# A change to a kernel

A Trainium2 kernel in Tile. Each change is traced through the code before it is run; then its result is given, and at the end why.

## The inputs

The reference program's inputs, by name, type and shape:

~~~text
x: float32 [16, 128, 256]
ctx_1024: float32 [16, 128, 256]
g_xattn: float32 [1]
g_ffn: float32 [1]
L0_xattn_wq: float32 [256, 256]
L0_xattn_bq: float32 [256]
L0_xattn_wk: float32 [256, 256]
L0_xattn_bk: float32 [256]
L0_xattn_wv: float32 [256, 256]
L0_xattn_bv: float32 [256]
L0_xattn_wo: float32 [256, 256]
L0_xattn_bo: float32 [256]
L0_ffn_ln_gamma: float32 [256]
L0_ffn_ln_beta: float32 [256]
L0_ffn_Wr: float32 [8, 256]
L0_ffn_W12: float32 [8, 2048, 256]
L0_ffn_W3: float32 [8, 256, 1024]
~~~

## The kernel

This version passes the check below.

~~~python
from contextlib import ExitStack
import concourse.bass as bass
import concourse.tile as tile
from concourse import mybir
from concourse.masks import make_identity
from concourse._compat import with_exitstack
F32 = mybir.dt.float32
BF16 = mybir.dt.bfloat16
I32 = mybir.dt.int32
AF = mybir.ActivationFunctionType
ALU = mybir.AluOpType
AX = mybir.AxisListType
PSUM = bass.MemoryType.PSUM
PE = mybir.EngineType.PE
ACT = mybir.EngineType.Activation
DVE = mybir.EngineType.DVE
DRAM = bass.MemoryType.DRAM
P = 128
D = 256
DC = D // P
NB = 16
NT = NB * P
GB = 4
NG = NB // GB
GT = GB * P
H = 16
HD = D // H
NS = 4
E = 8
K = 2
FF = 1024
FC = FF // P
CAP = 640
CT = CAP // P
NA = E * CT
NW = CT - 1
BANK = 512
ROW = D + E + 1
LN_EPS = 1e-5
CLAMP = 10000.0
MASKED = -1e30
@with_exitstack
def flamingo_block(
    ctx: ExitStack,
    tc: tile.TileContext,
    x: bass.AP,
    ctxT: bass.AP,
    g_xattn: bass.AP,
    g_ffn: bass.AP,
    wqT: bass.AP,
    bq: bass.AP,
    wkT: bass.AP,
    bk: bass.AP,
    wvT: bass.AP,
    bv: bass.AP,
    woT: bass.AP,
    bo: bass.AP,
    gamma: bass.AP,
    beta: bass.AP,
    wrT: bass.AP,
    w12T: bass.AP,
    w3T: bass.AP,
    out: bass.AP,
):
    nc = tc.nc
    const = ctx.enter_context(tc.tile_pool(name="const", bufs=1))
    dram = ctx.enter_context(tc.tile_pool(name="dram", bufs=1, space=DRAM))
    wpool = ctx.enter_context(tc.tile_pool(name="wpool", bufs=2))
    slot_d = dram.tile([E * CAP + K * NT, ROW], F32, name="slot_d")
    acc_d = dram.tile([NT + P, D], F32, name="acc_d")
    xs = []
    ctxs = []
    def load_group(g):
        xg = const.tile([P, GB, D], F32, name=f"x_{g}")
        nc.sync.dma_start(xg, x[g * GB : (g + 1) * GB].rearrange("b t d -> t b d"))
        xs.append(xg)
        cg = const.tile([P, DC, GT], F32, name=f"ctx_{g}")
        nc.sync.dma_start(
            cg, ctxT[:, g * GT : (g + 1) * GT].rearrange("(c p) t -> p c t", p=P)
        )
        ctxs.append(cg)
    def load_square(src, name):
        t = const.tile([P, DC, D], F32, name=name)
        nc.sync.dma_start(t, src.rearrange("(c p) o -> p c o", p=P))
        return t
    def load_col(src, name):
        t = const.tile([P, DC], F32, name=name)
        with nc.allow_non_contiguous_dma(reason="one bias per partition"):
            nc.scalar.dma_start(t, src.rearrange("(c p) -> p c", p=P))
        return t
    def load_row(src, name, n=D):
        t = const.tile([P, n], F32, name=name)
        nc.scalar.dma_start(t, src.partition_broadcast(P))
        return t
    load_group(0)
    wk_sb = load_square(wkT, "wk_sb")
    wq_sb = load_square(wqT, "wq_sb")
    wv_sb = load_square(wvT, "wv_sb")
    wo_sb = load_square(woT, "wo_sb")
    wr_sb = const.tile([P, DC, E], F32, name="wr_sb")
    nc.sync.dma_start(wr_sb, wrT.rearrange("(c p) e -> p c e", p=P))
    bk_sb = load_col(bk, "bk_sb")
    bq_sb = load_col(bq, "bq_sb")
    bv_sb = load_col(bv, "bv_sb")
    bo_sb = load_row(bo, "bo_sb")
    ga_sb = load_row(gamma, "ga_sb")
    be_sb = load_row(beta, "be_sb")
    gx_sb = load_row(g_xattn, "gx_sb", 1)
    gf_sb = load_row(g_ffn, "gf_sb", 1)
    for g in range(1, NG):
        load_group(g)
    ident = const.tile([P, P], F32, name="ident")
    make_identity(nc, ident)
    ident_b = const.tile([P, P], BF16, name="ident_b")
    nc.vector.tensor_copy(ident_b, ident)
    causal = const.tile([P, 4, P], BF16, name="causal")
    nc.gpsimd.memset(causal, 0.0)
    nc.gpsimd.affine_select(
        out=causal,
        in_=causal,
        compare_op=ALU.is_ge,
        fill=MASKED,
        base=0,
        pattern=[[0, 4], [-1, P]],
        channel_multiplier=1,
    )
    lower = const.tile([P, P], F32, name="lower")
    nc.gpsimd.memset(lower, 1.0)
    nc.gpsimd.affine_select(
        out=lower,
        in_=lower,
        compare_op=ALU.is_gt,
        fill=0.0,
        base=0,
        pattern=[[1, P]],
        channel_multiplier=-1,
    )
    ones = const.tile([P, P], F32, name="ones")
    nc.gpsimd.memset(ones, 1.0)
    iota_i = const.tile([P, E], I32, name="iota_i")
    nc.gpsimd.iota(iota_i, pattern=[[1, E]], base=0, channel_multiplier=0)
    iota_f = const.tile([P, E], F32, name="iota_f")
    nc.vector.tensor_copy(iota_f, iota_i)
    tok_i = const.tile([P, NB], I32, name="tok_i")
    nc.gpsimd.iota(tok_i, pattern=[[P, NB]], base=0, channel_multiplier=1)
    tok_f = const.tile([P, NB], F32, name="tok_f")
    nc.vector.tensor_copy(tok_f, tok_i)
    zrow = const.tile([P, ROW], F32, name="zrow")
    nc.gpsimd.memset(zrow, 0.0)
    nc.vector.tensor_scalar(
        zrow[:, ROW - 1 : ROW], tok_f[:, 0:1], float(NT), None, ALU.add
    )
    nc.sync.dma_start(
        slot_d[0 : E * CAP, :].rearrange("(a p) r -> p a r", p=P),
        zrow.unsqueeze(1).to_broadcast([P, NA, ROW]),
    )
    nc.sync.dma_start(acc_d[NT : NT + P, :], zrow[:, 0:D])
    def load_expert(e):
        w12 = wpool.tile([P, DC, 2 * FF], F32, tag="w12", name=f"w12_{e}")
        for c in range(DC):
            nc.sync.dma_start(w12[:, c, :], w12T[e, c * P : (c + 1) * P, :])
        w3 = wpool.tile([P, FC, D], F32, tag="w3", name=f"w3_{e}")
        nc.sync.dma_start(w3, w3T[e].rearrange("(c p) d -> p c d", p=P))
        return w12, w3
    weights = {0: load_expert(0), 1: load_expert(1)}
    past_i = const.tile([P, K, NB], I32, name="past_i")
    nc.gpsimd.iota(
        past_i, pattern=[[P, K], [K * P, NB]], base=E * CAP + 1, channel_multiplier=1
    )
    past = const.tile([P, K, NB], F32, name="past")
    nc.vector.tensor_copy(past, past_i)
    first = const.tile([P, E], F32, name="first")
    nc.vector.tensor_scalar(first, iota_f, float(CAP), 1.0, ALU.mult, ALU.add)
    rev = const.tile([P, E], F32, name="rev")
    nc.vector.tensor_scalar(rev, iota_f, -1.0, float(E), ALU.mult, ALU.add)
    sofar = const.tile([P, E], F32, name="sofar")
    nc.vector.memset(sofar, 0.0)
    par = const.tile([P, 2], F32, name="par")
    idv = ident.rearrange("p (s a j) -> p s a j", s=NS, a=2)
    for a in range(2):
        nc.vector.tensor_reduce(par[:, a : a + 1], idv[:, :, a, :], AX.XY, ALU.add)
    minus_half = const.tile([P, GB], F32, name="minus_half")
    nc.gpsimd.memset(minus_half, -0.5)
    tgx = const.tile([P, 1], F32, name="tgx")
    nc.scalar.activation(tgx, gx_sb, AF.Tanh)
    tgf = const.tile([P, 1], F32, name="tgf")
    nc.scalar.activation(tgf, gf_sb, AF.Tanh)
    bkp = const.tile([P, DC, 2], F32, name="bkp")
    for a in range(2):
        nc.vector.tensor_scalar(bkp[:, :, a], bk_sb, par[:, a : a + 1], None, ALU.mult)
    bqs = const.tile([P, DC], F32, name="bqs")
    nc.vector.tensor_scalar(bqs, bq_sb, HD**-0.5, None, ALU.mult)
    bvb = const.tile([P, DC, P], F32, name="bvb")
    nc.vector.tensor_copy(bvb, bv_sb.unsqueeze(2).to_broadcast([P, DC, P]))
    bog = const.tile([P, D], F32, name="bog")
    vps = []
    for i in range(2):
        vp = const.tile([P, GB, H, 2 * HD], F32, name=f"vp_{i}")
        nc.gpsimd.memset(vp, 0.0)
        vps.append(vp)
    sel = const.tile([H, DC, NS, 2, HD], F32, name="sel")
    nc.gpsimd.memset(sel, 0.0)
    for oc in range(DC):
        nc.gpsimd.affine_select(
            out=sel[:, oc, :, :, :],
            in_=sel[:, oc, :, :, :],
            compare_op=ALU.not_equal,
            fill=1.0,
            base=-2 * oc,
            pattern=[[-2 * DC, NS], [-1, 2], [0, HD]],
            channel_multiplier=1,
        )
    logits = const.tile([P, NB, E], F32, name="logits")
    ysbs = []
    for i in range(2):
        ysb = const.tile([P, CT, D], F32, name=f"ysb_{i}")
        nc.gpsimd.memset(ysb, 0.0)
        ysbs.append(ysb)
    slot = const.tile([P, K, NB], I32, name="slot")
    width = const.tile([1, E], I32, name="width")
    with tc.tile_pool(name="grp", bufs=2) as grp, tc.tile_pool(
        name="wk", bufs=2
    ) as wk, tc.tile_pool(name="small", bufs=4) as small, tc.tile_pool(
        name="ps_s", bufs=3, space=PSUM
    ) as ps_s, tc.tile_pool(name="ps_m", bufs=2, space=PSUM) as ps_m:
        xns, keos, xnTs, qTs, xn2s = {}, {}, {}, {}, {}
        def unit_k(g, oc):
            xg, cg = xs[g], ctxs[g]
            if oc == 0:
                st = small.tile([P, GB, 6], F32, tag="st", name=f"st_{g}")
                mv = small.tile([P, GB, 2], F32, tag="mv", name=f"mv_{g}")
                for i in range(GB):
                    nc.vector.bn_stats(st[:, i, :], xg[:, i, :])
                    nc.vector.bn_aggr(mv[:, i, :], st[:, i, :])
                ve = small.tile([P, GB], F32, tag="ve", name=f"ve_{g}")
                nc.vector.tensor_scalar(ve, mv[:, :, 1], LN_EPS, None, ALU.add)
                rs = small.tile([P, GB], F32, tag="rs", name=f"rs_{g}")
                nc.gpsimd.tensor_tensor(rs, ve, minus_half, ALU.pow)
                xn = grp.tile([P, GB, D], F32, tag="xn", name=f"xn_{g}", bufs=1)
                for b in range(GB):
                    nc.vector.tensor_scalar(
                        xn[:, b, :],
                        xg[:, b, :],
                        mv[:, b, 0:1],
                        rs[:, b : b + 1],
                        ALU.subtract,
                        ALU.mult,
                    )
                    nc.gpsimd.tensor_tensor(xg[:, b, :], xg[:, b, :], bog, ALU.add)
                xns[g] = xn
                keos[g] = grp.tile([P, DC, GB, 2, P], F32, tag="keo", name=f"keo_{g}")
            pk = ps_m.tile([P, GT], F32, tag="m", name=f"pk_{g}_{oc}")
            for c in range(DC):
                nc.tensor.matmul(
                    pk,
                    lhsT=wk_sb[:, c, oc * P : (oc + 1) * P],
                    rhs=cg[:, c, :],
                    start=(c == 0),
                    stop=(c == DC - 1),
                )
            for a in range(2):
                nc.scalar.activation(
                    keos[g][:, oc, :, a, :],
                    pk.rearrange("p (b t) -> p b t", b=GB),
                    AF.Identity,
                    bias=bkp[:, oc, a : a + 1],
                    scale=par[:, a : a + 1],
                )
        def unit_t(g):
            xnTs[g] = grp.tile([P, DC, GT], F32, tag="xnT", name=f"xnT_{g}", bufs=1)
            for c in range(DC):
                pt = ps_m.tile([P, GT], F32, tag="m", name=f"pt_{g}_{c}")
                for b in range(GB):
                    nc.tensor.transpose(
                        pt[:, b * P : (b + 1) * P],
                        xns[g][:, b, c * P : (c + 1) * P],
                        ident,
                    )
                nc.scalar.copy(xnTs[g][:, c, :], pt)
            qTs[g] = grp.tile([P, DC, GT], F32, tag="qT", name=f"qT_{g}")
        def unit_q(g, oc):
            pq = ps_m.tile([P, GT], F32, tag="m", name=f"pq_{g}_{oc}")
            for c in range(DC):
                nc.tensor.matmul(
                    pq,
                    lhsT=wq_sb[:, c, oc * P : (oc + 1) * P],
                    rhs=xnTs[g][:, c, :],
                    start=(c == 0),
                    stop=(c == DC - 1),
                )
            nc.scalar.activation(
                qTs[g][:, oc, :],
                pq,
                AF.Identity,
                bias=bqs[:, oc : oc + 1],
                scale=HD**-0.5,
            )
        def unit_v(g, bs):
            cg, vp = ctxs[g], vps[g % 2]
            vpv = vp.rearrange("p b (k a) (h d) -> p b k a h d", a=2, h=2)
            for b in bs:
                pv = ps_m.tile([P, D], F32, tag="m", name=f"pv_{g}_{b}")
                for c in range(DC):
                    nc.tensor.matmul(
                        pv,
                        lhsT=cg[:, c, b * P : (b + 1) * P],
                        rhs=wv_sb[:, c, :],
                        start=(c == 0),
                        stop=(c == DC - 1),
                    )
                pvv = pv.rearrange("p (k a d) -> p k a d", a=2, d=HD)
                for a in range(2):
                    nc.scalar.copy(vpv[:, b, :, a, a, :], pvv[:, :, a, :])
        def unit_bias():
            pbv = ps_m.tile([P, D], F32, tag="m", name="pbv")
            for c in range(DC):
                nc.tensor.matmul(
                    pbv,
                    lhsT=bvb[:, c, :],
                    rhs=wo_sb[:, c, :],
                    start=(c == 0),
                    stop=(c == DC - 1),
                )
            nc.vector.tensor_tensor(bog, pbv, bo_sb, ALU.add)
            nc.vector.tensor_scalar(bog, bog, tgx[:, 0:1], None, ALU.mult)
        def scores(t):
            g, b = divmod(t, GB)
            qT, keo = qTs[g], keos[g]
            pss = []
            for q in range(2):
                psc = ps_s.tile([P, 2, 2 * DC, P], F32, tag="s", name=f"ps_{t}_{q}")
                for i in range(2):
                    nc.tensor.matmul(
                        psc[:, i, :, :], lhsT=ident_b, rhs=causal, start=True, stop=False
                    )
                pss.append(psc)
            for oc in range(DC):
                for s in range(NS):
                    rows = slice(32 * s, 32 * s + 32)
                    nc.tensor.matmul(
                        pss[s // 2][:, s % 2, 2 * oc : 2 * oc + 2, :],
                        lhsT=qT[rows, oc, b * P : (b + 1) * P],
                        rhs=keo[rows, oc, b, :, :],
                        start=False,
                        stop=(oc == DC - 1),
                    )
            prs = []
            sm = small.tile([P, 2, 2, 2 * DC], F32, tag="sm", name=f"sm_{t}")
            for q in range(2):
                mx = small.tile([P, 2, 2 * DC], F32, tag="mx", name=f"mx_{t}_{q}")
                nc.vector.tensor_reduce(mx, pss[q], AX.X, ALU.max, negate=True)
                pr = wk.tile([P, 2, 2 * DC, P], F32, tag="pr", name=f"pr_{t}_{q}", bufs=4)
                for i in range(2):
                    for j in range(2 * DC):
                        nc.scalar.activation(
                            pr[:, i, j, :],
                            pss[q][:, i, j, :],
                            AF.Exp,
                            bias=mx[:, i, j : j + 1],
                        )
                nc.vector.tensor_reduce(sm[:, q, :, :], pr, AX.X, ALU.add)
                prs.append(pr)
            rd = small.tile([P, H], F32, tag="rd", name=f"rd_{t}")
            nc.vector.reciprocal(rd, sm.rearrange("p q i j -> p (q i j)"))
            return prs, rd
        def turned(t, q, prs):
            ppt = ps_s.tile([P, 2, 2 * DC, P], F32, tag="s", name=f"pp_{t}_{q}")
            for i in range(2):
                for j in range(2 * DC):
                    nc.tensor.transpose(ppt[:, i, j, :], prs[0][q][:, i, j, :], ident)
            prT = wk.tile([P, 2, 2 * DC, P], F32, tag="prT", name=f"prT_{t}_{q}", bufs=3)
            nc.scalar.copy(prT, ppt)
            return prT
        def weighted(t, prTs, rd):
            g, b = divmod(t, GB)
            vp = vps[g % 2]
            prd = ps_m.tile([H, P], F32, tag="m", name=f"prd_{t}")
            nc.tensor.transpose(prd, rd, ident)
            rdT = wk.tile([H, P], F32, tag="rdT", name=f"rdT_{t}")
            nc.vector.tensor_copy(rdT, prd)
            po = ps_m.tile([P, 2, DC, P], F32, tag="m", name=f"po_{t}")
            for oc in range(DC):
                for a in range(2):
                    for s in range(NS):
                        h = oc * (H // DC) + 2 * s + a
                        nc.tensor.matmul(
                            po[32 * s : 32 * s + 32, 0, oc, :],
                            lhsT=vp[:, b, h, :],
                            rhs=prTs[s // 2][:, s % 2, 2 * oc + a, :],
                            start=(a == 0),
                            stop=(a == 1),
                        )
            return po, rdT
        def divided(t, po, rd):
            for oc in range(DC):
                nc.tensor.matmul(
                    po[:, 1, oc, :],
                    lhsT=sel[:, oc, :, :, :].rearrange("k s a d -> k (s a d)"),
                    rhs=rd,
                    start=True,
                    stop=True,
                )
            rb = wk.tile([P, DC, P], F32, tag="rb", name=f"rb_{t}")
            nc.scalar.copy(rb, po[:, 1, :, :])
            oT = wk.tile([P, DC, P], F32, tag="oT", name=f"oT_{t}")
            nc.vector.tensor_tensor(oT, po[:, 0, :, :], rb, ALU.mult)
            return oT
        def attended(t, oT):
            g, b = divmod(t, GB)
            x1 = xs[g][:, b, :]
            pp = ps_m.tile([P, D], F32, tag="m", name=f"pp_{t}")
            for c in range(DC):
                nc.tensor.matmul(
                    pp,
                    lhsT=oT[:, c, :],
                    rhs=wo_sb[:, c, :],
                    start=(c == 0),
                    stop=(c == DC - 1),
                )
            nc.vector.scalar_tensor_tensor(x1, pp, tgx[:, 0:1], x1, ALU.mult, ALU.add)
            st = small.tile([P, 6], F32, tag="st1", name=f"st1_{t}")
            nc.vector.bn_stats(st, x1)
            mv = small.tile([P, 2], F32, tag="mv1", name=f"mv1_{t}")
            nc.vector.bn_aggr(mv, st)
            ve = small.tile([P, 1], F32, tag="ve1", name=f"ve1_{t}")
            nc.vector.tensor_scalar(
                ve, mv[:, 1:2], 1.0 + LN_EPS, LN_EPS * LN_EPS, ALU.mult, ALU.add
            )
            rs = small.tile([P, 1], F32, tag="rs1", name=f"rs1_{t}")
            nc.gpsimd.tensor_tensor(rs, ve, minus_half[:, 0:1], ALU.pow)
            h2 = wk.tile([P, D], F32, tag="h2", name=f"h2_{t}")
            nc.vector.tensor_scalar(
                h2, x1, mv[:, 0:1], rs[:, 0:1], ALU.subtract, ALU.mult
            )
            if b == 0:
                xn2s[g] = grp.tile([P, GB, ROW], F32, tag="xn2", name=f"xn2_{g}")
                nc.gpsimd.tensor_copy(
                    xn2s[g][:, :, ROW - 1], tok_f[:, g * GB : (g + 1) * GB]
                )
            xn2 = xn2s[g]
            nc.gpsimd.tensor_tensor(h2, h2, ga_sb, ALU.mult)
            normed = nc.gpsimd.tensor_tensor(xn2[:, b, 0:D], h2, be_sb, ALU.add).ins
            if b == GB - 1:
                rows = slice(g * GT, (g + 1) * GT)
                nc.sync.dma_start(
                    acc_d[rows, :].rearrange("(b t) d -> t b d", t=P), xs[g]
                )
            return normed
        def facing(t):
            g, b = divmod(t, GB)
            pxt = ps_m.tile([P, DC, P], F32, tag="m", name=f"pxt_{t}")
            for c in range(DC):
                nc.tensor.transpose(
                    pxt[:, c, :], xn2s[g][:, b, c * P : (c + 1) * P], ident
                )
            x2T = wk.tile([P, DC, P], F32, tag="x2T", name=f"x2T_{t}")
            nc.scalar.copy(x2T, pxt)
            return x2T
        def routed(t, x2T):
            pl = ps_m.tile([P, E], F32, tag="m", name=f"pl_{t}")
            for c in range(DC):
                nc.tensor.matmul(
                    pl,
                    lhsT=x2T[:, c, :],
                    rhs=wr_sb[:, c, :],
                    start=(c == 0),
                    stop=(c == DC - 1),
                )
            nc.vector.tensor_scalar(
                logits[:, t, :], pl, CLAMP, -CLAMP, ALU.min, ALU.max
            )
        def units(g):
            if g == NG:
                return [lambda: None] * 8
            return [
                lambda: unit_k(g, 0),
                lambda: unit_k(g, 1),
                lambda: unit_t(g),
                lambda: unit_q(g, 0),
                lambda: unit_q(g, 1),
                lambda: unit_v(g, (0, 1)),
                lambda: None,
                lambda: unit_v(g, (2, 3)),
            ]
        def chosen(t0, n):
            def rt(name, shape=(P, GB, E)):
                t = small.tile(list(shape), F32, tag=name, name=f"{name}_{t0}", bufs=2)
                return t[:, :, 0:n, :] if len(shape) == 4 else t[:, 0:n]
            def over_e(v):
                return v.unsqueeze(2).to_broadcast([P, n, E])
            revs = rev.unsqueeze(1).to_broadcast([P, n, E])
            lg = logits[:, t0 : t0 + n, :]
            lmax = rt("lmax", (P, GB))
            nc.vector.tensor_reduce(lmax, lg, AX.X, ALU.max)
            z = rt("z")
            nc.vector.tensor_tensor(z, lg, over_e(lmax), ALU.subtract)
            probs = rt("probs")
            nc.scalar.activation(probs, z, AF.Exp)
            oh = rt("oh", (P, K, GB, E))
            mark = rt("mark")
            nc.vector.scalar_tensor_tensor(mark, z, 0.0, revs, ALU.is_equal, ALU.mult)
            top = rt("top", (P, GB))
            nc.vector.tensor_reduce(top, mark, AX.X, ALU.max)
            nc.vector.tensor_tensor(oh[:, 0], mark, over_e(top), ALU.is_equal)
            den = rt("den", (P, GB))
            nc.vector.tensor_reduce(den, probs, AX.X, ALU.add)
            nc.vector.tensor_scalar(den, den, 1e-12, None, ALU.add)
            nc.vector.reciprocal(den, den)
            nc.vector.tensor_tensor(probs, probs, over_e(den), ALU.mult)
            key = rt("key")
            nc.vector.tensor_scalar(key, probs, 0.0, -1e30, ALU.is_equal, ALU.mult)
            nc.vector.tensor_tensor(key, key, z, ALU.add)
            nc.vector.scalar_tensor_tensor(key, oh[:, 0], -1e32, key, ALU.mult, ALU.add)
            nc.vector.tensor_reduce(top, key, AX.X, ALU.max)
            nc.vector.tensor_tensor(mark, key, over_e(top), ALU.is_equal)
            nc.vector.tensor_tensor(mark, mark, revs, ALU.mult)
            nc.vector.tensor_reduce(top, mark, AX.X, ALU.max)
            nc.vector.tensor_tensor(oh[:, 1], mark, over_e(top), ALU.is_equal)
            used = rt("used")
            nc.vector.tensor_tensor(used, oh[:, 0], oh[:, 1], ALU.add)
            return t0, n, rt, probs, oh, used
        def placed(t0, n, rt, probs, oh, used):
            rank = ps_m.tile([P, GB, E], F32, tag="m", name=f"rank_{t0}")[:, 0:n, :]
            nc.tensor.matmul(rank, lhsT=lower, rhs=used, start=True, stop=False)
            for i in range(n):
                prev = sofar if i == 0 else used[:, i - 1, :]
                nc.tensor.matmul(
                    rank[:, i:n, :],
                    lhsT=ones,
                    rhs=prev.unsqueeze(1).to_broadcast([P, n - i, E]),
                    start=False,
                    stop=(i == n - 1),
                )
            place = rt("place")
            nc.vector.tensor_tensor(
                place, rank, first.unsqueeze(1).to_broadcast([P, n, E]), ALU.add
            )
            nc.vector.scalar_tensor_tensor(
                place, rank, float(CAP), place, ALU.is_lt, ALU.mult
            )
            own = rt("own", (P, K, GB, E))
            nc.vector.tensor_tensor(
                own, oh, place.unsqueeze(1).to_broadcast([P, K, n, E]), ALU.mult
            )
            at = small.tile([P, K, GB], F32, tag="at", name=f"at_{t0}")[:, :, 0:n]
            nc.vector.tensor_reduce(at, own, AX.X, ALU.add)
            off = small.tile([P, K, GB], F32, tag="off", name=f"off_{t0}")[:, :, 0:n]
            nc.vector.scalar_tensor_tensor(
                off, at, 0.0, past[:, :, t0 : t0 + n], ALU.is_equal, ALU.mult
            )
            nc.vector.scalar_tensor_tensor(
                slot[:, :, t0 : t0 + n], at, -1.0, off, ALU.add, ALU.add
            )
            nc.vector.scalar_tensor_tensor(
                probs, probs, tgf[:, 0:1], used, ALU.mult, ALU.mult
            )
            g, b = divmod(t0, GB)
            nc.vector.scalar_tensor_tensor(
                xn2s[g][:, b : b + n, D : D + E], place, 0.0, probs, ALU.is_gt, ALU.mult
            )
            sums = small.tile([P, E], F32, tag="sums", name=f"sums_{t0}")
            nc.vector.tensor_reduce(sums, used.rearrange("p n e -> p e n"), AX.X, ALU.add)
            nc.vector.tensor_tensor(sofar, sofar, sums, ALU.add)
        sent = []
        def send(t, k):
            g, b = divmod(t, GB)
            d = nc.gpsimd.indirect_dma_start(
                out=slot_d,
                out_offset=bass.IndirectOffsetOnAxis(ap=slot[:, k, t : t + 1], axis=0),
                in_=xn2s[g][:, b, :],
                in_offset=None,
            ).ins
            for o in sent:
                tc.declare_no_dep(d, o, reason="disjoint rows")
            sent.append(d)
        ROUTES = {5: (0, 4), 9: (4, 4), 13: (8, 4), 15: (12, 2), 16: (14, 1), 17: (15, 1)}
        with tc.manual_schedule(engines={PE}):
            unit_bias()
            todo = units(0)
            for i in range(5):
                todo[i]()
            prs = scores(0)
            todo[5]()
            todo[7]()
            pend, oT, routing = None, None, None
            waiting = []
            for t in range(NB + 2):
                if t % GB == 0 and t < NB:
                    todo = units(t // GB + 1)
                elif t == NB:
                    todo = units(NG)
                one, two = todo[2 * (t % GB) : 2 * (t % GB) + 2]
                if 1 <= t <= NB:
                    oT = divided(t - 1, *pend)
                if t + 1 < NB:
                    nxt = scores(t + 1)
                if t < NB:
                    prTs = [turned(t, 0, prs)]
                if 2 <= t:
                    x2T = facing(t - 2)
                one()
                if routing is not None:
                    placed(*routing)
                    waiting += [
                        (u, k) for u in range(routing[0], sum(routing[0:2])) for k in range(K)
                    ]
                    routing = None
                if t < NB:
                    prTs.append(turned(t, 1, prs))
                if 1 <= t <= NB:
                    normed = attended(t - 1, oT)
                if waiting:
                    with tc.issue_after(normed):
                        for _ in range(min(len(waiting), 3 if t < 14 else 4)):
                            send(*waiting.pop(0))
                if 2 <= t:
                    routed(t - 2, x2T)
                if t in ROUTES:
                    routing = chosen(*ROUTES[t])
                if t < NB:
                    pend = weighted(t, prTs, prs[1])
                two()
                if t + 1 < NB:
                    prs = nxt
            placed(*routing)
            for k in range(K):
                send(routing[0], k)
            assert not waiting
            count = ps_m.tile([P, E], F32, tag="m", name="count")
            nc.tensor.matmul(count, lhsT=ones, rhs=sofar, start=True, stop=True)
            over = small.tile([P, E], F32, name="over", bufs=1)
            nc.vector.tensor_scalar(over, count, float(2 * P), None, ALU.is_gt)
            for j in range(3, CT):
                nc.vector.scalar_tensor_tensor(
                    over, count, float(P * j), over, ALU.is_gt, ALU.add
                )
            nc.vector.tensor_copy(width, over[0:1, :])
    with tc.tile_pool(name="ffn", bufs=2) as ffn, tc.tile_pool(
        name="gat", bufs=3
    ) as gat, tc.tile_pool(
        name="pf_t", bufs=2, space=PSUM
    ) as pf_t, tc.tile_pool(name="pf_g", bufs=1, space=PSUM) as pf_g:
        def fill(e):
            rows = gat.tile([P, CT, ROW], F32, tag="rows", name=f"rows_{e}")
            src = slot_d[e * CAP : (e + 1) * CAP, :].rearrange("(s p) r -> p s r", p=P)
            if e == 0:
                for s in range(CT):
                    q = nc.sync if s % 2 == 0 else nc.scalar
                    d = q.dma_start(rows[:, s, :], src[:, s, :]).ins
                    for o in sent:
                        tc.add_manual_dep(
                            d,
                            o.name,
                            mybir.DependencyInfo(
                                mybir.DependencyClass.Sync, mybir.DependencyReason.DATA
                            ),
                            reason="a slot's row may come from any of these",
                        )
            else:
                nc.sync.dma_start(rows, src)
            tok = gat.tile([P, CT], I32, tag="tok", name=f"tok_{e}")
            nc.gpsimd.tensor_copy(tok, rows[:, :, ROW - 1])
            return rows, tok
        def turned(e, rows):
            bufT = ffn.tile([P, DC, CAP], F32, tag="bufT", name=f"bufT_{e}")
            for s in range(CT):
                pt = pf_t.tile([P, DC, P], F32, tag="t", name=f"pxr_{e}_{s}")
                for c in range(DC):
                    nc.tensor.transpose(
                        pt[:, c, :], rows[:, s, c * P : (c + 1) * P], ident
                    )
                nc.scalar.copy(bufT[:, :, s * P : (s + 1) * P], pt)
            return bufT
        gates, ups, sgs, pys = [], [], [], []
        for i in range(2):
            gates.append(pf_g.tile([P, BANK], F32, name=f"pg_{i}"))
            ups.append(pf_g.tile([P, BANK], F32, name=f"pu_{i}"))
            sgs.append(ffn.tile([P, BANK], F32, name=f"sg_{i}", bufs=1))
            pys.append(pf_g.tile([P, D], F32, name=f"py_{i}"))
        def up(w12, bufT, hT, m):
            n = m * P
            if n <= BANK:
                passes = ((0, n),)
            else:
                passes = ((0, n // 2), (n // 2, n))
            for lo, hi in passes:
                for f in range(FC):
                    pg, pu, sg = gates[f % 2], ups[f % 2], sgs[f % 2]
                    for ps, f0 in ((pg, f * P), (pu, FF + f * P)):
                        for c in range(DC):
                            nc.tensor.matmul(
                                ps[:, 0 : hi - lo],
                                lhsT=w12[:, c, f0 : f0 + P],
                                rhs=bufT[:, c, lo:hi],
                                start=(c == 0),
                                stop=(c == DC - 1),
                            )
                    nc.scalar.activation(sg[:, 0 : hi - lo], pg[:, 0 : hi - lo], AF.Silu)
                    nc.vector.tensor_tensor(
                        hT[:, f, lo:hi], pu[:, 0 : hi - lo], sg[:, 0 : hi - lo], ALU.mult
                    )
        def down(e, w3, hT, rows, left, ysb, s):
            py = pys[s % 2]
            for f in range(FC):
                nc.tensor.matmul(
                    py,
                    lhsT=hT[:, f, s * P : (s + 1) * P],
                    rhs=w3[:, f, :],
                    start=(f == 0),
                    stop=(f == FC - 1),
                )
            weight = rows[:, s, D + e : D + e + 1]
            if left is None:
                nc.vector.tensor_scalar(ysb[:, s, :], py, weight, None, ALU.mult)
            else:
                nc.vector.scalar_tensor_tensor(
                    ysb[:, s, :], py, weight, left[:, s, :], ALU.mult, ALU.add
                )
        def add(tok, ysb, s):
            nc.gpsimd.indirect_dma_start(
                out=acc_d,
                out_offset=bass.IndirectOffsetOnAxis(ap=tok[:, s : s + 1], axis=0),
                in_=ysb[:, s, :],
                in_offset=None,
                compute_op=ALU.add,
            )
        def fetch(tok):
            left = ffn.tile([P, CT, D], F32, name="left", bufs=1)
            for s in range(CT):
                nc.gpsimd.indirect_dma_start(
                    out=left[:, s, :],
                    out_offset=None,
                    in_=acc_d,
                    in_offset=bass.IndirectOffsetOnAxis(ap=tok[:, s : s + 1], axis=0),
                )
            return left
        rows_out = out.rearrange("b t d -> (b t) d")
        def write(tok, ysb, s):
            return nc.gpsimd.indirect_dma_start(
                out=rows_out,
                out_offset=bass.IndirectOffsetOnAxis(ap=tok[:, s : s + 1], axis=0),
                in_=ysb[:, s, :],
                in_offset=None,
                bounds_check=NT - 1,
                oob_is_err=False,
            )
        def load_width(e):
            ap = width[0:1, e : e + 1]
            return {
                PE: nc.tensor.value_load(ap, min_val=0, max_val=NW - 1),
                ACT: nc.scalar.value_load(ap, min_val=0, max_val=NW - 1),
                DVE: nc.vector.value_load(ap, min_val=0, max_val=NW - 1),
            }
        with tc.manual_schedule(engines={PE}):
            nw = load_width(0)
            tc.switch_hint(nw, NW, label="width_0")
            rows, tok = fill(0)
            bufT = turned(0, rows)
            nxt = fill(1)
            left = None
            for e in range(E):
                w12, w3 = weights.pop(e)
                hT = ffn.tile([P, FC, CAP], F32, tag="hT", name=f"hT_{e}")
                ysb = ysbs[e % 2]
                for case in tc.Switch(nw, NW, hint=f"width_{e}"):
                    up(w12, bufT, hT, case + 2)
                    for s in range(2, case + 2):
                        down(e, w3, hT, rows, left, ysb, s)
                if e + 1 < E:
                    nw = load_width(e + 1)
                    tc.switch_hint(nw, NW, label=f"width_{e + 1}")
                    bufT = turned(e + 1, nxt[0])
                for s in range(2):
                    down(e, w3, hT, rows, left, ysb, s)
                if e + 1 < E:
                    if e + 2 < E:
                        weights[e + 2] = load_expert(e + 2)
                        after = fill(e + 2)
                    for s in (2, 3, 4, 0, 1):
                        add(tok, ysb, s)
                    if e + 2 == E:
                        parts = 4
                        n = NT // parts
                        for i in range(parts):
                            nc.sync.dma_start(
                                rows_out[i * n : (i + 1) * n, :],
                                acc_d[i * n : (i + 1) * n, :],
                            )
                        left = fetch(nxt[1])
                    rows, tok = nxt
                    nxt = after
                else:
                    last = []
                    for s in (2, 3, 4, 0, 1):
                        w = write(tok, ysb, s).ins
                        for o in last:
                            tc.declare_no_dep(w, o, reason="disjoint rows")
                        last.append(w)
def _laid_out(inputs):
    import numpy as np
    a = {name: np.asarray(v) for name, v in inputs.items()}
    c = np.ascontiguousarray
    return [
        ("x", c(a["x"])),
        ("ctxT", c(a["ctx_1024"].reshape(NT, D).T)),
        ("g_xattn", c(a["g_xattn"])),
        ("g_ffn", c(a["g_ffn"])),
        ("wqT", c(a["L0_xattn_wq"].T)),
        ("bq", c(a["L0_xattn_bq"])),
        ("wkT", c(a["L0_xattn_wk"].T)),
        ("bk", c(a["L0_xattn_bk"])),
        ("wvT", c(a["L0_xattn_wv"].T)),
        ("bv", c(a["L0_xattn_bv"])),
        ("woT", c(a["L0_xattn_wo"].T)),
        ("bo", c(a["L0_xattn_bo"])),
        ("gamma", c(a["L0_ffn_ln_gamma"])),
        ("beta", c(a["L0_ffn_ln_beta"])),
        ("wrT", c(a["L0_ffn_Wr"].T)),
        ("w12T", c(a["L0_ffn_W12"].transpose(0, 2, 1))),
        ("w3T", c(a["L0_ffn_W3"].transpose(0, 2, 1))),
    ]
def kernel(**inputs):
    import concourse.bacc as _bacc
    import concourse.tile as _tile
    from concourse import mybir as _mybir
    from concourse.bass_utils import run_bass_kernel_spmd as _run
    nc = _bacc.Bacc("TRN2", target_bir_lowering=False, num_devices=1)
    arrays, args = {}, []
    for name, a in _laid_out(inputs):
        arrays[f"in_{name}_dram"] = a
        args.append(
            nc.dram_tensor(
                f"in_{name}_dram", a.shape, _mybir.dt.from_np(a.dtype), kind="ExternalInput"
            ).ap()
        )
    args.append(
        nc.dram_tensor("out_0_dram", (NB, P, D), _mybir.dt.float32, kind="ExternalOutput").ap()
    )
    with _tile.TileContext(nc) as tc:
        flamingo_block(tc, *args)
    r = _run(nc, [arrays], core_ids=[0])
    return r.results[0]["out_0_dram"]
~~~

## The check

Each version is built for the chip and then run in the instruction-level simulator with its race detector on. The run must end, and the outputs must be finite and agree with the reference within bounds. A version can fail by a data race, a semaphore race, a deadlock, NaN or inf, wrong values, a read of memory that it has not written, or a refusal by the build. The simulator fills memory that was never written with NaN and refuses most reads of bytes that still belong to an earlier tile. Tile gives a tile its slot at its first write; tiles of one tag take their slots in the order in which the code first writes them, while other ready work may be reordered; a deadlock over slots is found when the kernel is built.

## Change 1, to the kernel above

~~~diff
--- before.py
+++ after.py
@@ -221,33 +221,38 @@
     with tc.tile_pool(name="grp", bufs=2) as grp, tc.tile_pool(
         name="wk", bufs=2
     ) as wk, tc.tile_pool(name="small", bufs=4) as small, tc.tile_pool(
-        name="ps_s", bufs=3, space=PSUM
-    ) as ps_s, tc.tile_pool(name="ps_m", bufs=2, space=PSUM) as ps_m:
+        name="ps_s", bufs=2, space=PSUM
+    ) as ps_s, tc.tile_pool(name="ps_t", bufs=1, space=PSUM) as ps_t, tc.tile_pool(name="ps_m", bufs=2, space=PSUM) as ps_m:
         xns, keos, xnTs, qTs, xn2s = {}, {}, {}, {}, {}
+        def measured(g, bs):
+            n = len(bs)
+            st = small.tile([P, n, 6], F32, tag=f"st{n}", name=f"st_{g}_{bs[0]}")
+            mv = small.tile([P, n, 2], F32, tag=f"mv{n}", name=f"mv_{g}_{bs[0]}")
+            for i, b in enumerate(bs):
+                nc.vector.bn_stats(st[:, i, :], xs[g][:, b, :])
+                nc.vector.bn_aggr(mv[:, i, :], st[:, i, :])
+            ve = small.tile([P, n], F32, tag=f"ve{n}", name=f"ve_{g}_{bs[0]}")
+            nc.vector.tensor_scalar(ve, mv[:, :, 1], LN_EPS, None, ALU.add)
+            rs = small.tile([P, n], F32, tag=f"rs{n}", name=f"rs_{g}_{bs[0]}")
+            nc.gpsimd.tensor_tensor(rs, ve, minus_half[:, 0:n], ALU.pow)
+            return mv, rs
+        def normed_x(g, bs, mv, rs):
+            xg = xs[g]
+            if bs[0] == 0:
+                xns[g] = grp.tile([P, GB, D], F32, tag="xn", name=f"xn_{g}", bufs=1)
+            for i, b in enumerate(bs):
+                nc.vector.tensor_scalar(
+                    xns[g][:, b, :],
+                    xg[:, b, :],
+                    mv[:, i, 0:1],
+                    rs[:, i : i + 1],
+                    ALU.subtract,
+                    ALU.mult,
+                )
+                nc.gpsimd.tensor_tensor(xg[:, b, :], xg[:, b, :], bog, ALU.add)
         def unit_k(g, oc):
-            xg, cg = xs[g], ctxs[g]
+            cg = ctxs[g]
             if oc == 0:
-                st = small.tile([P, GB, 6], F32, tag="st", name=f"st_{g}")
-                mv = small.tile([P, GB, 2], F32, tag="mv", name=f"mv_{g}")
-                for i in range(GB):
-                    nc.vector.bn_stats(st[:, i, :], xg[:, i, :])
-                    nc.vector.bn_aggr(mv[:, i, :], st[:, i, :])
-                ve = small.tile([P, GB], F32, tag="ve", name=f"ve_{g}")
-                nc.vector.tensor_scalar(ve, mv[:, :, 1], LN_EPS, None, ALU.add)
-                rs = small.tile([P, GB], F32, tag="rs", name=f"rs_{g}")
-                nc.gpsimd.tensor_tensor(rs, ve, minus_half, ALU.pow)
-                xn = grp.tile([P, GB, D], F32, tag="xn", name=f"xn_{g}", bufs=1)
-                for b in range(GB):
-                    nc.vector.tensor_scalar(
-                        xn[:, b, :],
-                        xg[:, b, :],
-                        mv[:, b, 0:1],
-                        rs[:, b : b + 1],
-                        ALU.subtract,
-                        ALU.mult,
-                    )
-                    nc.gpsimd.tensor_tensor(xg[:, b, :], xg[:, b, :], bog, ALU.add)
-                xns[g] = xn
                 keos[g] = grp.tile([P, DC, GB, 2, P], F32, tag="keo", name=f"keo_{g}")
             pk = ps_m.tile([P, GT], F32, tag="m", name=f"pk_{g}_{oc}")
             for c in range(DC):
@@ -258,26 +263,33 @@
                     start=(c == 0),
                     stop=(c == DC - 1),
                 )
-            for a in range(2):
-                nc.scalar.activation(
-                    keos[g][:, oc, :, a, :],
-                    pk.rearrange("p (b t) -> p b t", b=GB),
-                    AF.Identity,
-                    bias=bkp[:, oc, a : a + 1],
-                    scale=par[:, a : a + 1],
-                )
+            def evict():
+                for a in range(2):
+                    nc.scalar.activation(
+                        keos[g][:, oc, :, a, :],
+                        pk.rearrange("p (b t) -> p b t", b=GB),
+                        AF.Identity,
+                        bias=bkp[:, oc, a : a + 1],
+                        scale=par[:, a : a + 1],
+                    )
+            return evict
         def unit_t(g):
             xnTs[g] = grp.tile([P, DC, GT], F32, tag="xnT", name=f"xnT_{g}", bufs=1)
+            pts = []
             for c in range(DC):
                 pt = ps_m.tile([P, GT], F32, tag="m", name=f"pt_{g}_{c}")
+                pts.append(pt)
                 for b in range(GB):
                     nc.tensor.transpose(
                         pt[:, b * P : (b + 1) * P],
                         xns[g][:, b, c * P : (c + 1) * P],
                         ident,
                     )
-                nc.scalar.copy(xnTs[g][:, c, :], pt)
             qTs[g] = grp.tile([P, DC, GT], F32, tag="qT", name=f"qT_{g}")
+            def evict():
+                for c in range(DC):
+                    nc.scalar.copy(xnTs[g][:, c, :], pts[c])
+            return evict
         def unit_q(g, oc):
             pq = ps_m.tile([P, GT], F32, tag="m", name=f"pq_{g}_{oc}")
             for c in range(DC):
@@ -288,18 +300,21 @@
                     start=(c == 0),
                     stop=(c == DC - 1),
                 )
-            nc.scalar.activation(
-                qTs[g][:, oc, :],
-                pq,
-                AF.Identity,
-                bias=bqs[:, oc : oc + 1],
-                scale=HD**-0.5,
-            )
+            def evict():
+                nc.scalar.activation(
+                    qTs[g][:, oc, :],
+                    pq,
+                    AF.Identity,
+                    bias=bqs[:, oc : oc + 1],
+                    scale=HD**-0.5,
+                )
+            return evict
         def unit_v(g, bs):
             cg, vp = ctxs[g], vps[g % 2]
             vpv = vp.rearrange("p b (k a) (h d) -> p b k a h d", a=2, h=2)
+            pvs = {}
             for b in bs:
-                pv = ps_m.tile([P, D], F32, tag="m", name=f"pv_{g}_{b}")
+                pvs[b] = pv = ps_m.tile([P, D], F32, tag="m", name=f"pv_{g}_{b}")
                 for c in range(DC):
                     nc.tensor.matmul(
                         pv,
@@ -308,9 +323,12 @@
                         start=(c == 0),
                         stop=(c == DC - 1),
                     )
-                pvv = pv.rearrange("p (k a d) -> p k a d", a=2, d=HD)
-                for a in range(2):
-                    nc.scalar.copy(vpv[:, b, :, a, a, :], pvv[:, :, a, :])
+            def evict():
+                for b in bs:
+                    pvv = pvs[b].rearrange("p (k a d) -> p k a d", a=2, d=HD)
+                    for a in range(2):
+                        nc.scalar.copy(vpv[:, b, :, a, a, :], pvv[:, :, a, :])
+            return evict
         def unit_bias():
             pbv = ps_m.tile([P, D], F32, tag="m", name="pbv")
             for c in range(DC):
@@ -344,30 +362,37 @@
                         start=False,
                         stop=(oc == DC - 1),
                     )
-            prs = []
+            mxs, prs = [], []
             sm = small.tile([P, 2, 2, 2 * DC], F32, tag="sm", name=f"sm_{t}")
             for q in range(2):
                 mx = small.tile([P, 2, 2 * DC], F32, tag="mx", name=f"mx_{t}_{q}")
                 nc.vector.tensor_reduce(mx, pss[q], AX.X, ALU.max, negate=True)
-                pr = wk.tile([P, 2, 2 * DC, P], F32, tag="pr", name=f"pr_{t}_{q}", bufs=4)
-                for i in range(2):
-                    for j in range(2 * DC):
-                        nc.scalar.activation(
-                            pr[:, i, j, :],
-                            pss[q][:, i, j, :],
-                            AF.Exp,
-                            bias=mx[:, i, j : j + 1],
-                        )
-                nc.vector.tensor_reduce(sm[:, q, :, :], pr, AX.X, ALU.add)
+                mxs.append(mx)
+            return pss, mxs, prs, sm
+        def exponents(t, q, lo, hi, sc):
+            pss, mxs, prs, sm = sc
+            if lo == 0:
+                pr = wk.tile([P, 2, 2 * DC, P], F32, tag="pr", name=f"pr_{t}_{q}", bufs=3)
                 prs.append(pr)
+            for h in range(lo, hi):
+                i, j = divmod(h, 2 * DC)
+                nc.scalar.activation(
+                    prs[q][:, i, j, :],
+                    pss[q][:, i, j, :],
+                    AF.Exp,
+                    bias=mxs[q][:, i, j : j + 1],
+                )
+        def summed(t, q, sc):
+            nc.vector.tensor_reduce(sc[3][:, q, :, :], sc[2][q], AX.X, ALU.add)
+        def inverted(t, sc):
             rd = small.tile([P, H], F32, tag="rd", name=f"rd_{t}")
-            nc.vector.reciprocal(rd, sm.rearrange("p q i j -> p (q i j)"))
-            return prs, rd
-        def turned(t, q, prs):
-            ppt = ps_s.tile([P, 2, 2 * DC, P], F32, tag="s", name=f"pp_{t}_{q}")
+            nc.vector.reciprocal(rd, sc[3].rearrange("p q i j -> p (q i j)"))
+            return rd
+        def turned(t, q, sc):
+            ppt = ps_t.tile([P, 2, 2 * DC, P], F32, tag="t", name=f"pp_{t}_{q}")
             for i in range(2):
                 for j in range(2 * DC):
-                    nc.tensor.transpose(ppt[:, i, j, :], prs[0][q][:, i, j, :], ident)
+                    nc.tensor.transpose(ppt[:, i, j, :], sc[2][q][:, i, j, :], ident)
             prT = wk.tile([P, 2, 2 * DC, P], F32, tag="prT", name=f"prT_{t}_{q}", bufs=3)
             nc.scalar.copy(prT, ppt)
             return prT
@@ -428,12 +453,16 @@
             )
             rs = small.tile([P, 1], F32, tag="rs1", name=f"rs1_{t}")
             nc.gpsimd.tensor_tensor(rs, ve, minus_half[:, 0:1], ALU.pow)
+            return mv, rs
+        def scaled(t, mv, rs):
+            g, b = divmod(t, GB)
+            x1 = xs[g][:, b, :]
             h2 = wk.tile([P, D], F32, tag="h2", name=f"h2_{t}")
             nc.vector.tensor_scalar(
                 h2, x1, mv[:, 0:1], rs[:, 0:1], ALU.subtract, ALU.mult
             )
             if b == 0:
-                xn2s[g] = grp.tile([P, GB, ROW], F32, tag="xn2", name=f"xn2_{g}")
+                xn2s[g] = grp.tile([P, GB, ROW], F32, tag="xn2", name=f"xn2_{g}", bufs=3)
                 nc.gpsimd.tensor_copy(
                     xn2s[g][:, :, ROW - 1], tok_f[:, g * GB : (g + 1) * GB]
                 )
@@ -471,7 +500,7 @@
             )
         def units(g):
             if g == NG:
-                return [lambda: None] * 8
+                return [lambda: lambda: None] * 8
             return [
                 lambda: unit_k(g, 0),
                 lambda: unit_k(g, 1),
@@ -479,7 +508,7 @@
                 lambda: unit_q(g, 0),
                 lambda: unit_q(g, 1),
                 lambda: unit_v(g, (0, 1)),
-                lambda: None,
+                lambda: lambda: None,
                 lambda: unit_v(g, (2, 3)),
             ]
         def chosen(t0, n):
@@ -574,54 +603,84 @@
                 tc.declare_no_dep(d, o, reason="disjoint rows")
             sent.append(d)
         ROUTES = {5: (0, 4), 9: (4, 4), 13: (8, 4), 15: (12, 2), 16: (14, 1), 17: (15, 1)}
-        with tc.manual_schedule(engines={PE}):
+        with tc.manual_schedule(engines={PE, ACT, DVE}):
+            todo = units(0)
+            for i in range(2):
+                todo[i]()()
+            every = list(range(GB))
+            normed_x(0, every, *measured(0, every))
+            for i in range(2, 5):
+                todo[i]()()
+            sc = scores(0)
             unit_bias()
-            todo = units(0)
-            for i in range(5):
-                todo[i]()
-            prs = scores(0)
-            todo[5]()
-            todo[7]()
-            pend, oT, routing = None, None, None
+            exponents(0, 0, 0, H // 2, sc)
+            summed(0, 0, sc)
+            exponents(0, 1, 0, H // 2, sc)
+            todo[5]()()
+            normed_x(1, every, *measured(1, every))
+            todo[7]()()
+            pend, routing = None, None
             waiting = []
             for t in range(NB + 2):
-                if t % GB == 0 and t < NB:
-                    todo = units(t // GB + 1)
-                elif t == NB:
-                    todo = units(NG)
+                if t % GB == 0:
+                    todo = units(min(t // GB + 1, NG))
                 one, two = todo[2 * (t % GB) : 2 * (t % GB) + 2]
-                if 1 <= t <= NB:
+                now, nxt = t < NB, t + 1 < NB
+                back = 1 <= t <= NB
+                if now:
+                    summed(t, 1, sc)
+                    rd = inverted(t, sc)
+                if back:
                     oT = divided(t - 1, *pend)
-                if t + 1 < NB:
-                    nxt = scores(t + 1)
-                if t < NB:
-                    prTs = [turned(t, 0, prs)]
+                if nxt:
+                    scn = scores(t + 1)
+                if now:
+                    prTs = [turned(t, 0, sc)]
+                if routing is not None and not now:
+                    placed(*routing)
                 if 2 <= t:
                     x2T = facing(t - 2)
-                one()
+                if back:
+                    norm = attended(t - 1, oT)
                 if routing is not None:
-                    placed(*routing)
+                    if now:
+                        placed(*routing)
                     waiting += [
                         (u, k) for u in range(routing[0], sum(routing[0:2])) for k in range(K)
                     ]
                     routing = None
-                if t < NB:
-                    prTs.append(turned(t, 1, prs))
-                if 1 <= t <= NB:
-                    normed = attended(t - 1, oT)
+                if nxt:
+                    exponents(t + 1, 0, 0, H // 4, scn)
+                evict = one()
+                evict()
+                ahead = t >= 2 and t - 2 < GB * (NG - 2)
+                if ahead:
+                    g, b = divmod(t - 2, GB)
+                    mv_rs = measured(g + 2, [b])
+                if now:
+                    prTs.append(turned(t, 1, sc))
+                if back:
+                    normed = scaled(t - 1, *norm)
                 if waiting:
                     with tc.issue_after(normed):
                         for _ in range(min(len(waiting), 3 if t < 14 else 4)):
                             send(*waiting.pop(0))
                 if 2 <= t:
                     routed(t - 2, x2T)
+                if now:
+                    pend = weighted(t, prTs, rd)
+                if nxt:
+                    exponents(t + 1, 0, H // 4, H // 2, scn)
+                    summed(t + 1, 0, scn)
+                if ahead:
+                    normed_x(g + 2, [b], *mv_rs)
                 if t in ROUTES:
                     routing = chosen(*ROUTES[t])
-                if t < NB:
-                    pend = weighted(t, prTs, prs[1])
-                two()
-                if t + 1 < NB:
-                    prs = nxt
+                evict = two()
+                if nxt:
+                    exponents(t + 1, 1, 0, H // 2, scn)
+                    sc = scn
+                evict()
             placed(*routing)
             for k in range(K):
                 send(routing[0], k)
~~~

### Trace

1. The diff, hunk by hunk.
- Pools: `ps_s` goes from 3 bufs to 2, and a new `ps_t` has 1 buf, tag "t".
- LayerNorm leaves `unit_k` for `measured` (tags `st{n}`, `mv{n}`, `ve{n}`, `rs{n}`) and `normed_x` (tag "xn", plus the gpsimd add of `bog` into `xg`).
- `unit_k`, `unit_t`, `unit_q` and `unit_v` now return an `evict` closure holding the ACT reads of tag "m".
- `scores` is split into `scores`, `exponents`, `summed` and `inverted`; "pr" goes from 4 bufs to 3. `turned` uses `ps_t`.
- `attended` returns `mv, rs`; `scaled` does the rest; "xn2" gets 3 bufs.
- The empty units become `lambda: lambda: None`.
- The main loop is reordered, and ACT and DVE join PE under `manual_schedule`. `unit_bias` moves after `scores(0)`.

2. PSUM space. A "s" tile is 2*4*128 fp32 = 4 KiB, two banks. `ps_s` takes 2*2 = 4 banks, `ps_t` takes 2, `ps_m` takes 2. The total is 8, and the Trainium skill's PSUM page gives 8 banks per partition. The space closes exactly.

3. `ps_s` with two slots. `scores(t + 1)` needs both tiles of t free. Their readers are the two `tensor_reduce` maxima and the exponents for q=0 and q=1, all emitted in the prelude (t=0) or in iteration t-1. None depends on a later PE instruction, so no cycle forms. `ps_t` with one slot: `turned(t, 1)` waits for the ACT copy of `turned(t, 0)`, which is emitted earlier on ACT and waits only on earlier transposes.

4. "pr" with 3 slots. In iteration t, `pr_t_0` and `pr_t_1` are live and `pr_{t+1}_0` takes the third slot. `pr_{t+1}_1` is first written after `turned(t, 0)` and `summed(t, 0)`, both earlier in program order. It reuses the slot of `pr_t_0`, at t=0 and at t=14 alike.

5. Tag "m" with deferred evicts. Does `unit_v` deadlock at t=2, where `two` is `todo[5]`? `po_2` stays live until `divided(2)` at t=3, leaving one slot. `pv_1_0` takes it and `pv_1_1` needs it back. On PE, the evict copies of b=0 wait only on the matmuls of `pv_1_0`. On ACT they stand after `exponents(3, 1, ...)`, which needs the scores already issued on PE. ACT can therefore free the slot while PE waits, and `pv_1_1` goes on. For `unit_t` both `pt` tiles are live together at t=1. The earlier `pxt`, `pp` and `po_0` have readers emitted before, so two slots suffice.

6. New operands. `minus_half[:, 0:n]` is [P, n] against `ve` [P, n] for n=1 and n=4, in SBUF on gpsimd. `mv[:, i, 0:1]` and `rs[:, i : i + 1]` use the local index i, which matches `measured`. Every `unit_*` returns an evict, the empty units included, so each double call is legal.

7. Moved reads: who writes `bog` before `normed_x` reads it? `bog = const.tile([P, D], F32, name="bog")` has no memset. Its only writers are in `unit_bias`: `nc.vector.tensor_tensor(bog, pbv, bo_sb, ALU.add)` and the scaling by `tgx`. Before the change `unit_bias()` stood first in the schedule block. The new order is `todo[0]()()`, `todo[1]()()`, `normed_x(0, every, *measured(0, every))`, units 2 to 4, `sc = scores(0)`, and then `unit_bias()`.

8. First trip of `normed_x(0, [0, 1, 2, 3], ...)`: for b=0 it emits `nc.gpsimd.tensor_tensor(xg[:, b, :], xg[:, b, :], bog, ALU.add)`, and the same for b=1, 2, 3. All four reads of `bog` are traced before any write of it. Can dependency tracking put the write first? Tile derives order from the traced access history, so a read traced first is ordered before the later write as a WAR, not after it. GpSimd is outside `manual_schedule`, but that frees only independent work. The tile would moreover have no slot yet, since a slot comes with the first write. The read therefore meets bytes never written. `normed_x(1, ...)` comes after `unit_bias` and is sound.

9. Blocks of "xn" for groups 2 and 3. `ahead` holds for t=2 to 9: t=2 gives group 2 b=0, t=3 b=1, t=4 b=2, t=5 b=3. `unit_t(2)` is `todo[2]` of `units(2)`, set at t=4, so it is `one` at t=5. In iteration t=5 `evict = one()` comes before `measured(2, [3])` and before `normed_x(g + 2, [b], *mv_rs)`.

10. Does anything else write `xns[2][:, 3, :]` earlier? No: `normed_x` is the only writer of "xn", and `xn_2` is created at t=2 with bs = [0]. At t=5 the transposes over `for b in range(GB)` read block 3 while only blocks 0 to 2 are written. The slot last held `xn_1`, so this too is a read of bytes that `xn_2` never wrote. Group 3 repeats it at t=9.

11. Remaining places. `normed` is set at t=1 by `scaled`, and `waiting` first fills at t=6, so `issue_after(normed)` has its instruction. "xn2" with 3 bufs grows by 4*265*4 = 4240 bytes per partition, while one "pr" slot (4096) is dropped, so growth is small.

12. Weighing. Space, slots and engine order close. The read of `bog` in the prelude is certain on every schedule and comes first; the read of block 3 of `xn_2` at t=5 comes later. The expected failure is a read of memory not yet written. The NaN fill would show next only if such a read were let through.

Verdict before the run: it reads memory that it has not written, or goes out of bounds (chance of passing: 2 in 100).

### Result

The version read memory that it had not written, or went out of bounds.

~~~text
RuntimeError: Attempt to read data for sbuf tensor bog_173 (id: 53) accessed memory that's uninitialized
~~~

## Trying a fix

Steps 7 and 8 found the fault: `bog_173` is the `bog` tile that `normed_x(0, ...)` reads ahead of `unit_bias()`. Steps 9 and 10 found its hidden twin, block 3 of `xn_2` and `xn_3`. Repair needs both writers traced before their readers, and the split kept.

~~~diff
--- before.py
+++ after.py
@@ -608,4 +608,5 @@
             for i in range(2):
                 todo[i]()()
+            unit_bias()
             every = list(range(GB))
             normed_x(0, every, *measured(0, every))
@@ -613,5 +614,4 @@
                 todo[i]()()
             sc = scores(0)
-            unit_bias()
             exponents(0, 0, 0, H // 2, sc)
             summed(0, 0, sc)
@@ -654,7 +654,7 @@
                 evict = one()
                 evict()
-                ahead = t >= 2 and t - 2 < GB * (NG - 2)
+                ahead = t >= 1 and t - 1 < GB * (NG - 2)
                 if ahead:
-                    g, b = divmod(t - 2, GB)
+                    g, b = divmod(t - 1, GB)
                     mv_rs = measured(g + 2, [b])
                 if now:
~~~

`bog` is written before any `normed_x`. Blocks of `xn_2` are written at t=1 to 4 and of `xn_3` at t=5 to 8, ahead of `unit_t` at t=5 and t=9. The single "xn" slot is the new risk, yet each first block follows the transposes of the previous group at t=1 and t=5. Tile sizes and counts stay as they were. A further fault hidden by the early stop remains possible, but seems unlikely. Chance of passing: 88 in 100.

The patched version passed the check.

The run confirms that the patched version passes in the simulator; it was not run on a chip. The patch cures the fault, since the real bias is written before all of its readers. It gives up the later place of `unit_bias()` behind `scores(0)`; taking the add of `bog` out of `normed_x` and placing it after `unit_bias()` would keep it. The `ahead` hunk had no run alone, so its need rests on the code (steps 9 and 10) and not on a run.

## Why change 1 failed

Dependencies follow the traced order of accesses, so a read traced ahead of the first write waits for no write; the write is merely ordered after it. That rule comes from Tile. In the passing kernel `unit_bias()` stood first in the schedule block, ahead of the add.

The same rule covers the blocks of "xn": a full read must be traced after the write of its last block, which the old `unit_k` ensured by filling all blocks at once.

A chip would be harmed too. By the code, group 0's residual would take whatever bytes lay in that slot and never receive its bias (not run).

The trace in hindsight. The forecast was right, and by the real cause; steps 7 and 8 decided it. These details are loose, and none changes a conclusion: step 3 lets the ACT copy of `turned(t, 0)` wait only on transposes, but from t=2 it also waits for the matmuls of `weighted(t - 2)`, the last readers of its "prT" slot; step 5 names an earlier `pxt` at t=1, but `facing` first runs at t=2, and step 6 says that every `unit_*` returns an evict, but `unit_bias` returns none and is called only singly.

The second fault, in steps 9 and 10, recounts correctly from the code. The failing run stopped at `bog`, so that fault was never shown by a run, and the patched version mends both at once. The patched version keeps the PSUM, "pr" and tag "m" arrangements, so the closures of steps 2 to 5 hold in the simulator.

To carry over. When a producer call is moved later, or a reader earlier, list every reader of the tile it writes, including adds buried in helpers, and check that each is traced after the last write whose value it needs; here that is the scaling of `bog` by `tgx`. Where a tile is now filled block by block across iterations, compare the trip of the last block with the trip of the first full read and, where they are the same trip, as at t=5 here, the order inside it.
